# A change to a kernel

A Trainium2 kernel in raw Bass. Each change is traced through the code before it is run; then its result is given, and at the end why.

## The inputs

From the reference program:

~~~python
kernel_name = 'mk_prb_d1_jaxref_r4_9d6eb3'
_drawn_inputs = setup_inputs
def setup_inputs(seed: int=0):
    np.random.seed(seed)
    _w = jnp.asarray
    def _L0_attn_setup():
        import jax, jax.numpy as jnp
        import numpy as np
        N_HEAD = 16
        MA_K = 0.02
        LEAKY_SLOPE = 0.02
        NEG_INF = -1000000000.0
        def _heads(t, H):
            B, T, C = t.shape
            return t.reshape(B, T, H, C // H).transpose(0, 2, 1, 3)
        key = jax.random.key(seed)
        k1, k2, k3, k4 = jax.random.split(key, 4)
        B, T, C = (2, 512, 256)
        x = jax.random.normal(k1, (B, T, C), dtype=jnp.float32)
        s = 1.0 / np.sqrt(C)
        W_attn = jax.random.normal(k2, (C, 2 * C), dtype=jnp.float32) * s
        W_k2 = jax.random.normal(k3, (C, C), dtype=jnp.float32) * s
        W_proj = jax.random.normal(k4, (C, C), dtype=jnp.float32) * s
        return {'x': x, 'W_attn': W_attn, 'W_k2': W_k2, 'W_proj': W_proj}
    _L0_attn_in = _L0_attn_setup()
    def _L0_ffn_setup():
        import jax, jax.numpy as jnp
        import numpy as np
        DIM = 256
        def _reference_tuple_inner(x, W_r, W_k, W_v, mu_r, mu_k):
            B, T, C = x.shape
            x_prev = jnp.concatenate([jnp.zeros((B, 1, C), x.dtype), x[:, :-1, :]], axis=1)
            xr = mu_r * x + (1.0 - mu_r) * x_prev
            xk = mu_k * x + (1.0 - mu_k) * x_prev
            r = jax.nn.sigmoid(jnp.einsum('btc,dc->btd', xr, W_r))
            k = jnp.einsum('btc,dc->btd', xk, W_k)
            k_act = jnp.square(jax.nn.relu(k))
            out = r * jnp.einsum('btc,dc->btd', k_act, W_v)
            new_state = x[:, -1, :]
            return (out, new_state)
        key = jax.random.key(seed)
        ks = jax.random.split(key, 6)
        B, T, C = (8, 512, DIM)
        x = jax.random.normal(ks[0], (B, T, C), dtype=jnp.float32)
        s = 1.0 / np.sqrt(C)
        W_r = jax.random.uniform(ks[1], (C, C), jnp.float32, -s, s)
        W_k = jax.random.uniform(ks[2], (C, C), jnp.float32, -s, s)
        W_v = jax.random.uniform(ks[3], (C, C), jnp.float32, -s, s)
        mu_r = jax.random.uniform(ks[4], (C,), jnp.float32)
        mu_k = jax.random.uniform(ks[5], (C,), jnp.float32)
        return {'x': x, 'W_r': W_r, 'W_k': W_k, 'W_v': W_v, 'mu_r': mu_r, 'mu_k': mu_k}
    _L0_ffn_in = _L0_ffn_setup()
    _d = {'L0_attn_x': _L0_attn_in['x'], 'L0_attn_W_attn': _L0_attn_in['W_attn'], 'L0_attn_W_k2': _L0_attn_in['W_k2'], 'L0_attn_W_proj': _L0_attn_in['W_proj'], 'L0_ffn_W_r': _L0_ffn_in['W_r'], 'L0_ffn_W_k': _L0_ffn_in['W_k'], 'L0_ffn_W_v': _L0_ffn_in['W_v'], 'L0_ffn_mu_r': _L0_ffn_in['mu_r'], 'L0_ffn_mu_k': _L0_ffn_in['mu_k']}
    _x0 = _d['L0_attn_x']
    _d['L0_attn_x'] = jax.random.normal(jax.random.fold_in(jax.random.key(seed), 1), (4, 2048, 256), dtype=_x0.dtype)
    del _x0
    return _d
def setup_inputs(seed=0):
    import zlib
    import numpy as np
    out = dict(_drawn_inputs(seed))
    spreads = {}
    factors = {'L0_attn_W_k2': 64.0,
     'L0_ffn_W_r': 8.0,
     'L0_ffn_W_k': 8.0,
     'L0_ffn_W_v': 8.0,
     'L0_ffn_mu_r': 8.0,
     'L0_ffn_mu_k': 8.0,
     'L0_attn_W_attn': 8.0,
     'L0_attn_W_proj': 6.532}
    for name, (base, spread) in spreads.items():
        noise = np.random.default_rng([zlib.crc32(name.encode()), seed]).standard_normal(out[name].shape)
        drawn = base * np.exp(spread * noise) if base else spread * noise
        out[name] = jnp.asarray(drawn.astype(out[name].dtype))
    for name, factor in factors.items():
        out[name] = (out[name] * factor).astype(out[name].dtype)
    return out
~~~

## The kernel

This version passes the check below. Parts that the changes do not touch are left out, as marked.

~~~python
import concourse.bass as bass
from concourse import mybir
from contextlib import ExitStack
FP32 = mybir.dt.float32
BF16 = mybir.dt.bfloat16
ALU = mybir.AluOpType
ACT = mybir.ActivationFunctionType
AX = mybir.AxisListType
B, T, C = 4, 2048, 256
H = 16
D = C // H
P = 128
CB = C // P
CH = 512
NTILE = B * T // P
TPC = CH // P
CPB = T // CH
TPB = T // P
QH = 4
QPB = H // QH
NQ = B * QPB
PAD = 32
NS = 3
SCALE = 1.0 / float(D) ** 0.5
MA_K, SLOPE, EPS = 0.02, 0.02, 1e-5
MASKED = -1.0e30
Q_PARTS = (0, 1, 2, 0, 1, 0)
K_PARTS = (0, 0, 0, 1, 1, 2)
SR = D * len(Q_PARTS)
MR = SR + NS
START = 16
def at(i, count=1):
    return slice(i, i + count) if isinstance(i, int) else bass.ds(i, count)
class Scratch:
    def __init__(self, nc):
        def dram(name, shape, dt):
            return nc.dram_tensor(name, shape, dt, kind="Internal").ap()
        self.xn = dram("xn_scratch", [B * T + 1, C], FP32)
# ... lines 39 to 43 left out
        self.qa = dram("qa_scratch", [B, CB, P, T], FP32)
        self.ka = dram("ka_scratch", [B * T, C], FP32)
        self.res = dram("res_scratch", [B * T, C], FP32)
        self.y = dram("y_scratch", [NQ, P, T], FP32)
def project_stage(nc, ap, scr):
    with ExitStack() as ctx:
        def sb(name, shape, dt=FP32):
            return ctx.enter_context(nc.sbuf_tensor(name, shape, dt))
# ... lines 52 to 64 stand in the diff
        w_ffn = [sb(f"w_ffn{i}", [P, CB, C]) for i in range(3)]
        w_ffn_t = [sb(f"w_ffn_t{i}", [P, CB, C]) for i in range(3)]
        mu = sb("mu", [P, 2, CB])
        eps = sb("eps", [P, 1])
        zrow = sb("zrow", [1, C])
        ident = sb("p_ident", [P, P])
        xn = [sb(f"xn{i}", [P, TPC, C]) for i in range(2)]
        vpad = [sb(f"vpad{i}", [P, TPC, H, PAD]) for i in range(2)]
# ... lines 73 to 79 left out
        ka = sb("ka", [P, TPC, C])
        rgate = sb("rgate", [P, TPC, C])
        apart = sb("apart", [P, 2, CB, NS, CH], BF16)
        arest = [sb(f"arest{i}", [P, CB, CH]) for i in range(2)]
        krelu = sb("krelu", [P, CB, CH])
# ... lines 85 to 105 stand in the diff
        xnt_copied = loop_sem("xnt_copied")
        edge_done = loop_sem("edge_done")
        diff_done = loop_sem("diff_done")
# ... lines 109 to 129 left out
        rv_done = loop_sem("rv_done")
# ... lines 131 to 136 left out
        apart_stored = loop_sem("apart_stored")
        res_stored = loop_sem("res_stored")
        gate = sem("p_gate")
# ... lines 140 to 226 stand in the diff
                        n = b * CPB + c
                        cur, prev = xnt[c % 2], xnt[(c + 1) % 2]
# ... lines 229 to 238 left out
                        for use, dst, free in ((1, xk, kt_done), (0, xr, r_done)):
                            dve.wait_ge(free, START + n * 2)
                            for k in range(CB):
                                nc.vector.scalar_tensor_tensor(
                                    out=dst[:, k, :], in0=diff[:, k, :], scalar=mu[:, use, k:k + 1],
                                    in1=cur[:, k, 0:CH], op0=ALU.mult, op1=ALU.add).then_inc(mixed, 1)
# ... lines 245 to 263 left out
                        for m in range(CB):
                            dve.wait_ge(ahi_done, START + n * 3 + m + 2)
                            nc.vector.tensor_tensor(arest[1][:, m, :], bank[6 + m][:, :], apart[:, 1, m, 0, :],
                                                    ALU.subtract).then_inc(arest_done, 1)
                        for i in range(2):
# ... lines 269 to 286 stand in the diff
            @block.tensor
            def _(pe):
                def transpose_chunk(c, n):
                    pe.wait_ge(xn_done, START + n * TPC + TPC)
                    pe.wait_ge(relu_done, START + n * 2)
                    for k in range(CB):
                        for j in range(TPC):
                            last = nc.tensor.transpose(bank[k][:, P * j:P * (j + 1)],
                                                       xn[c % 2][:, j, P * k:P * (k + 1)], ident[:, :])
                        last.then_inc(xt_done, 1)
                def batch(b, last_batch):
                    for c in range(CPB):
# ... lines 299 to 301 left out
                        for m in range(4):
                            pe.wait_ge(gate_done if m < 2 else rv_done, START + n * 2)
# ... lines 304 to 341 left out
                        for u in range(2):
                            for j in range(2):
                                t0 = P * (2 * u + j)
                                for k in range(CB):
# ... lines 346 to 351 stand in the diff
                batch(B - 1, True)
            @block.scalar
            def _(act):
                def copy_xnt(c, n):
                    act.wait_ge(mixed, START + n * 4 - 4)
                    act.wait_ge(edge_done, START + n)
                    for k in range(CB):
# ... lines 359 to 364 stand in the diff
                        act.wait_ge(part_stored, START + n * 16 * 8)
                        act.wait_ge(qan_stored, START + n * 16)
                        act.wait_ge(arest_done, START + n * 3 - 2)
                        for m in range(4):
                            act.wait_ge(qk_done, START + n * 4 + m + 1)
                            nc.scalar.activation(part[:, m, 0, :], bank[2 + m][:, :], ACT.Copy).then_inc(hi_done, 1)
# ... lines 371 to 382 left out
                        nc.scalar.activation(apart[:, 0, :, 0, :], qan[:, :, :], ACT.Copy).then_inc(ahi_done, 1)
                        act.wait_ge(kact_done, START + n * 2)
                        for m in range(CB):
                            act.wait_ge(kt_done, START + n * 2 + m + 1)
                            nc.scalar.activation(krelu[:, m, :], bank[m][:, :], ACT.Relu).then_inc(relu_done, 1)
                        act.wait_ge(rv_done, START + n * 2)
                        for u in range(2):
                            act.wait_ge(r_done, START + n * 2 + u + 1)
                            nc.scalar.activation(rgate[:, 2 * u:2 * u + 2, :].rearrange("p a c -> p (a c)"),
                                                 bank[2 + u][:, :], ACT.Sigmoid).then_inc(gate_done, 1)
                        for m in range(CB):
                            act.wait_ge(kat_done, START + n * 2 + m + 1)
                            nc.scalar.activation(apart[:, 1, m, 0, :], bank[6 + m][:, :],
                                                 ACT.Copy).then_inc(ahi_done, 1)
                        if not (last and c == CPB - 1):
                            copy_xnt(c + 1, n + 1)
                        for i in range(2):
# ... lines 400 to 411 stand in the diff
                        pool.wait_ge(xn_done, START + n * TPC + TPC)
                        pool.wait_ge(v_stored[c % 2], START + (b * 2 + c // 2) * 16 * QPB)
                        pool.sem_inc(gate, 1)
                        nc.gpsimd.tensor_copy(vpad[c % 2][:, :, :, 0:D].rearrange("p j h d -> p (j h) d"),
                                              xn[c % 2][:, :, :].rearrange("p j (h d) -> p (j h) d", d=D)
                                              ).then_inc(vpad_done, 1)
                        pool.wait_ge(part_stored, START + n * 16 * 8)
                        for m in range(4):
                            pool.wait_ge(rest_done, START + n * 4 + m + 1)
                            pool.sem_inc(gate, 1)
                            nc.gpsimd.tensor_copy(part[:, m, 1, :], rest[m % 2][:, :]).then_inc(mid_done, 1)
                            pool.wait_ge(mid_done, START + n * 4 + m + 1)
                            nc.gpsimd.tensor_tensor(part[:, m, 2, :], rest[m % 2][:, :], part[:, m, 1, :],
                                                    ALU.subtract).then_inc(low_done, 1)
                        pool.wait_ge(v_done, START + n * 2)
                        for m in range(CB):
                            pool.wait_ge(relu_done, START + n * 2 + m + 1)
                            nc.gpsimd.tensor_tensor(kact[:, m, :], krelu[:, m, :], krelu[:, m, :],
                                                    ALU.mult).then_inc(kact_done, 1)
            @block.sync
# ... lines 432 to 437 stand in the diff
                        ts = slice(CH * c, CH * (c + 1))
                        sp.wait_ge(xn_done, START + n * TPC + TPC)
                        sp.dma_start(rows(scr.xn, n), xn[c % 2][:, :, :]).then_inc(xn_stored[c % 2], 16)
                        sp.wait_ge(vpad_done, START + n + 1)
                        for qd in range(QPB):
                            sp.dma_start(scr.v[at(b * QPB + qd), ts, :].rearrange("a (j p) w -> p (a j) w", p=P),
                                         vpad[c % 2][:, :, QH * qd:QH * (qd + 1), :].rearrange("p j h w -> p j (h w)")
# ... lines 445 to 456 left out
                        sp.dma_start(rows(scr.ka, n), ka[:, :, :]).then_inc(ka_stored, 16)
                        for i, dst in enumerate((scr.qa_part, scr.ka_part)):
                            sp.wait_ge(alow_done, START + n * 2 + i + 1)
                            for m in range(CB):
                                sp.dma_start(dst[at(b), :, P * m:P * (m + 1), ts].rearrange("a s r t -> (a r) s t"),
# ... lines 462 to 467 stand in the diff
                sp.wait_ge(part_stored, START + NC * 16 * 8)
                sp.wait_ge(qan_stored, START + NC * 16)
# ... lines 470 to 472 left out
def attention_stage(nc, scr):
    NK = T // P
    BUFS = 3
# ... lines 476 to 478 left out
    VQ = 2
    SEGS = CPB
# ... lines 481 to 487 left out
    def width(u):
        i, _, seg = u
# ... lines 490 to 497 left out
    with ExitStack() as ctx:
        def sb(name, shape, dt=FP32):
            return ctx.enter_context(nc.sbuf_tensor(name, shape, dt))
        def sem(name):
            return ctx.enter_context(nc.semaphore(name))
        qst = [sb(f"qst{i}", [P, QH, T], BF16) for i in range(BUFS)]
        kst = [sb(f"kst{i}", [P, QH, T], BF16) for i in range(BUFS)]
# ... lines 505 to 507 left out
        pmax = sb("pmax", [P, NK * QH, SEGS])
# ... lines 509 to 512 left out
        ident = sb("a_ident", [P, P], BF16)
        mask_kq = sb("mask_kq", [P, P], BF16)
        mask_qk = sb("mask_qk", [P, P], BF16)
        score = [ctx.enter_context(nc.psum_tensor(f"score{i}", [P, 2, CH], FP32)) for i in range(2)]
# ... lines 517 to 522 stand in the diff
            return loop_sems[-1]
        q_loaded = [loop_sem(f"q_loaded{i}") for i in range(BUFS)]
        v_loaded = [loop_sem(f"v_loaded{i}") for i in range(BUFS)]
        m_loaded = [loop_sem(f"m_loaded{i}") for i in range(BUFS)]
# ... lines 527 to 530 left out
        exp_done = loop_sem("exp_done")
        pv_done = loop_sem("pv_done")
# ... lines 533 to 560 stand in the diff
                for s in range(1, BUFS + 1):
                    step(r, s, True, True)
            step(NQ // BUFS, NQ % BUFS, False, True)
        def filled(r, s):
            return r + s // BUFS + 1
        with nc.Block() as block:
            @block.sync
            def _(sp):
                def load(n, buf):
# ... lines 570 to 577 left out
                    for i in range(VQ):
                        some = slice(NK // VQ * i, NK // VQ * (i + 1))
# ... lines 580 to 582 left out
                def store(n, c):
                    sp.wait_ge(acc_copied, START + (n - 1) * CPB + c + 1)
# ... lines 585 to 591 left out
                def step(r, s, more):
                    n = r * BUFS + s
                    sp.wait_ge(pv_done, START + (n - 1) * NB)
                    if more:
                        load(n + 1, (s + 1) % BUFS)
                    for c in range(CPB - 1):
# ... lines 598 to 603 stand in the diff
                with sp.Fori(0, (NQ - 1) // BUFS - 1) as r:
                    for s in range(1, BUFS + 1):
                        step(r, s, True)
                for s in range(1, BUFS + 1):
                    step((NQ - 1) // BUFS - 1, s, s < BUFS)
                for c in range(CPB):
                    store(NQ, c)
                for i in range(2):
                    sp.wait_ge(y_stored[i], START + NQ * CPB // 2 * 16)
            @block.tensor
            def _(pe):
# ... lines 615 to 626 left out
                def turn(r, s):
# ... lines 628 to 631 left out
                    pe.sem_inc(gate, 1)
# ... lines 633 to 651 left out
                def product(r, s, b):
# ... lines 653 to 657 left out
                    if j == 0:
                        pe.wait_ge(acc_copied, START + m * CPB + c)
                    for h in range(QH):
                        p = prob[(2 * (NB * (s - 1) + b) + h // 2) % (2 * PAIRS)]
                        last = nc.tensor.matmul(acc[PAD * h:PAD * (h + 1), cut(c, j):CH],
                                                v[:, j, PAD * h:PAD * (h + 1)], p[:, h % 2, 0:wd],
                                                start=(j == 0), stop=(j == TPC * (c + 1) - 1))
                    last.then_inc(pv_done, 1)
                def step(r, s, peaks, main):
# ... lines 667 to 676 stand in the diff
                    for b in range(NB):
                        todo = quota[b] - done if peaks else 0
                        gap = [todo // 3 + (todo % 3 > x) for x in range(3)]
                        for x in range(3):
# ... lines 681 to 684 left out
                            for _ in range(gap[x]):
                                peak(r, s, done)
                                done += 1
# ... lines 688 to 695 stand in the diff
                    if not main:
                        return
                    m = r * BUFS + s - 1
                    for b, (c, j) in enumerate(blocks):
                        wd = CH - cut(c, j)
                        act.wait_ge(pv_done, START + m * NB + b - PAIRS + 1)
                        for half in range(2):
                            p = prob[(2 * (NB * (s - 1) + b) + half) % (2 * PAIRS)]
                            act.wait_ge(scored, START + m * 2 * NB + 2 * b + half + 1)
                            nc.scalar.activation(p[:, :, 0:wd], score[half][:, :, 0:wd], ACT.Exp,
                                                 scale=SCALE).then_inc(exp_done, 1)
                        if c and j == 0:
                            copy_sums(m, c - 1, b)
                    copy_sums(m, CPB - 1, NB)
                def copy_sums(m, c, products):
                    act.wait_ge(pv_done, START + m * NB + products)
                    act.wait_ge(y_stored[c % 2], START + (m * (CPB // 2) + c // 2) * 16)
                    nc.scalar.activation(yt[c % 2][:, :], acc[:, :], ACT.Copy).then_inc(acc_copied, 1)
                steps(act, step)
            @block.vector
            def _(dve):
                def step(r, s, peaks, main):
                    if not peaks:
                        return
                    n = r * BUFS + s
                    for w, u in enumerate(units):
                        i, h, seg = u
                        dve.wait_ge(peak_scored, START + n * NU + w + 1)
                        if w == 0:
                            dve.wait_ge(nmax_done, START + n * 5)
                        nc.vector.tensor_reduce(pmax[:, NK * h + i, seg:seg + 1],
                                                slot[(NU * s + w) % SLOTS][:, 0:width(u)], AX.X,
                                                ALU.max).then_inc(peak_read, 1)
                    dve.wait_ge(peak_read, START + n * NU + NU - 1)
                    nc.vector.tensor_reduce(nmax[:, :], pmax[:, :, :], AX.X, ALU.max, negate=True
                                            ).then_inc(nmax_done, 1)
                    dve.wait_ge(nmax_done, START + n * 5 + 1)
                    nc.vector.tensor_copy(npart[:, 0, :], nmax[:, :]).then_inc(nmax_done, 1)
                    dve.wait_ge(nmax_done, START + n * 5 + 2)
                    nc.vector.tensor_tensor(nrest[:, :], nmax[:, :], npart[:, 0, :], ALU.subtract
                                            ).then_inc(nmax_done, 1)
                    dve.wait_ge(nmax_done, START + n * 5 + 3)
                    nc.vector.tensor_copy(npart[:, 1, :], nrest[:, :]).then_inc(nmax_done, 1)
                    dve.wait_ge(nmax_done, START + n * 5 + 4)
                    nc.vector.tensor_tensor(npart[:, 2, :], nrest[:, :], npart[:, 1, :], ALU.subtract
                                            ).then_inc(nmax_done, 1)
                    dve.wait_ge(peak_scored, START + n * NU + NU)
                    back = (s - 1) % BUFS
                    fills = r + (s - 1) // BUFS + 1
                    dve.wait_ge(m_loaded[back], START + 16 * NS * fills)
# ... lines 746 to 752 stand in the diff
    NI = TILES * B
    STEPS = TPB // TILES
    OUTS = 4
    GH = P // D
    items = [(2 * half + one, t) for half in range(B // 2) for t in range(TILES) for one in range(2)]
    closes = [t == TILES - 1 for _, t in items]
    FIRST = 1 + 2 * len(Q_PARTS)
    THEN = 4
    with ExitStack() as ctx:
        def sb(name, shape, dt=FP32):
            return ctx.enter_context(nc.sbuf_tensor(name, shape, dt))
        def sem(name):
            return ctx.enter_context(nc.semaphore(name))
        w_proj = sb("w_proj", [P, CB, C])
        ident = sb("m_ident", [P, P])
# ... lines 768 to 773 left out
        kst = [sb(f"m_kst{i}", [P, H, TILES * P], BF16) for i in range(B)]
# ... lines 775 to 792 left out
        consts = sem("m_consts")
        w_loaded = sem("m_w_loaded")
        gate = sem("m_gate")
        loop_sems = []
        def loop_sem(name):
            loop_sems.append(sem(name))
            return loop_sems[-1]
        loaded = [loop_sem(f"m_loaded{i}") for i in range(B)]
        rest_loaded = [loop_sem(f"m_rest_loaded{i}") for i in range(B)]
# ... lines 802 to 822 left out
        with nc.Block() as block:
            @block.sync
            def _(sp):
# ... lines 826 to 836 left out
                def load_rest(r, b):
# ... lines 838 to 840 left out
                    sp.dma_start(vnext[b][:, :, :], tokens(scr.xn, row + 1)).then_inc(rest_loaded[b], 16)
                    sp.dma_start(qa[b][:, :, :], scr.qa[b, :, :, columns(r)].rearrange("k p t -> p k t")
                                 ).then_inc(rest_loaded[b], 16)
                    sp.dma_start(ka[b][:, :, :], tokens(scr.ka, row)).then_inc(rest_loaded[b], 16)
                    sp.dma_start(res[b][:, :, :], tokens(scr.res, row)).then_inc(rest_loaded[b], 16)
# ... lines 846 to 852 left out
                def step(r, first, last):
                    for k in range(NI):
                        m = r * NI + k
                        if closes[k] and not last:
                            sp.wait_ge(a_done, START + m * QPB + QPB)
                            sp.sem_inc(gate, 1)
                            sp.wait_ge(yt_done, START + m + 1)
                            sp.sem_inc(gate, 1)
# ... lines 861 to 866 left out
                for s in loop_sems:
                    sp.sem_inc(s, START)
                for b in range(B):
                    load(0, b)
                    load_rest(0, b)
                    if b == 0:
                        sp.dma_start(w_proj[:, :, :], ap["w_proj"].rearrange("(k p) n -> p k n", p=P)
                                     ).then_inc(w_loaded, 16)
# ... lines 875 to 883 left out
            def _(pe):
# ... lines 885 to 976 left out
                pe.wait_ge(consts, CONSTS)
                pe.wait_ge(w_loaded, 16)
# ... lines 979 to 987 left out
            def _(pool):
                nc.gpsimd.memset(ident[:, :], 0.0).then_inc(consts, 1)
                nc.gpsimd.memset(strict[:, :], 1.0).then_inc(consts, 1)
                nc.gpsimd.memset(own[:, :], 1.0).then_inc(consts, 1)
                for i in range(2):
                    nc.gpsimd.memset(e[i][:, :, :], 0.0).then_inc(consts, 1)
                pool.wait_ge(consts, 5)
                nc.gpsimd.affine_select(out=ident[:, :], in_=ident[:, :], compare_op=ALU.not_equal, fill=1.0,
                                        base=0, pattern=[[-1, P]], channel_multiplier=1).then_inc(consts, 1)
                nc.gpsimd.affine_select(out=strict[:, :], in_=strict[:, :], compare_op=ALU.is_gt, fill=0.0,
                                        base=0, pattern=[[1, P]], channel_multiplier=-1).then_inc(consts, 1)
                rows = own[:, :].rearrange("p (g h) -> p g h", g=CB)
                nc.gpsimd.affine_select(out=rows, in_=rows, compare_op=ALU.is_ge, fill=0.0,
                                        base=0, pattern=[[0, CB], [-D, GH]], channel_multiplier=1).then_inc(consts, 1)
                pool.wait_ge(consts, 8)
                nc.gpsimd.affine_select(out=rows, in_=rows, compare_op=ALU.is_ge, fill=0.0,
                                        base=D - 1, pattern=[[0, CB], [D, GH]],
                                        channel_multiplier=-1).then_inc(consts, 1)
                for b in range(B):
                    nc.gpsimd.memset(state[b][:, :], 0.0).then_inc(consts, 1)
# ... lines 1008 to 1015 left out
                def keep(r, k):
# ... lines 1017 to 1019 left out
                    nc.gpsimd.tensor_tensor(state[items[k][0]][:, :], state[items[k][0]][:, :], snew[k % 2][:, :],
                                            ALU.add).then_inc(state_done, 1)
                pool.wait_ge(consts, CONSTS)
# ... lines 1023 to 1032 left out
            def _(act):
                def back(r, k):
                    m = r * NI + k
                    act.wait_ge(o_done, START + m + 1)
                    act.wait_ge(z_done, START + m - 1)
                    nc.scalar.activation(y2t[k % 2][:, :], obank[:, :, :].rearrange("p q t -> p (q t)"),
                                         ACT.Copy).then_inc(y2t_done, 1)
                def both(r, k):
                    m = r * NI + k
                    act.wait_ge(w_done, START + m + 1)
                    act.wait_ge(p_done, START + m - 1)
                    nc.scalar.activation(ysumt[k % 2][:, :, :].rearrange("p g t -> p (g t)"), zbank[:, 0:C],
                                         ACT.Copy).then_inc(ysumt_done, 1)
                def step(r, first):
                    for k in range(NI):
                        if not (first and k == 0):
                            both(r + (k - 1) // NI, (k - 1) % NI)
                        back(r, k)
                step(0, True)
                with act.Fori(1, STEPS) as r:
                    step(r, False)
                both(STEPS - 1, NI - 1)
            @block.vector
            def _(dve):
                def attention(r, k):
# ... lines 1058 to 1060 left out
                    nc.vector.reciprocal(den[k % 2][:, :], sums[:, :, D]).then_inc(den_done, 1)
# ... lines 1062 to 1064 left out
                    nc.vector.tensor_tensor(y[k % 2][:, :, :], sums[:, :, 0:D],
                                            den[k % 2][:, :].unsqueeze(2).to_broadcast([P, H, D]),
                                            ALU.mult).then_inc(y_done, 1)
                def masks(r, k):
                    m = r * NI + k
                    dve.wait_ge(o_done, START + m - 1)
                    for a in range(QPB):
                        dve.wait_ge(a_done, START + m * QPB + a + 1)
                        nc.vector.tensor_tensor(am[k % 2][:, a, :, :], abank[a][:, :, :],
                                                strict[:, :].unsqueeze(1).to_broadcast([P, QH, P]),
                                                ALU.mult).then_inc(am_done, 1)
                def carried(r, k):
# ... lines 1077 to 1080 left out
                    nc.vector.tensor_tensor(yi[k % 2][:, :, :], kbank[:, 0:C].rearrange("p (h d) -> p h d", d=D),
                                            y[k % 2][:, :, :], ALU.add).then_inc(yi_done, 1)
# ... lines 1083 to 1123 left out
def build(nc, x, w_attn, w_k2, w_proj, w_r, w_k, w_v, mu_r, mu_k, out):
    ap = dict(x=x, w_attn=w_attn, w_k2=w_k2, w_proj=w_proj, w_r=w_r, w_k=w_k, w_v=w_v,
              mu_r=mu_r, mu_k=mu_k, out=out)
    scr = Scratch(nc)
# ... lines 1128 to 1151 left out
~~~

## The check

Each version is built for the chip and then run in the instruction-level simulator with its race detector on. The run must end, and the outputs must be finite and agree with the reference within bounds. A version can fail by a data race, a semaphore race, a deadlock, NaN or inf, wrong values, a read of memory that it has not written, or a refusal by the build. The simulator fills memory that was never written with NaN and refuses most reads of bytes that still belong to an earlier tile. The race detector takes semaphore waits and drains, with what follows from them, as order. Queue order serves between TensorE's matmuls and transposes, except in the row-tile case below; on another engine it does not order a compute instruction's write after an earlier compute instruction's read, whatever the distance. It also counts as data races, when nothing orders them, two engines on one PSUM bank and 32-partition quadrant, reads included; two matmuls from different row tiles of one tiling mode into one bank and quadrant; and two Pool instructions in which different Q7 cores both read or both write the same 16 partitions, the cores being counted from each operand's start partition. A wait on an engine's compute instruction covers its earlier compute instructions. Most reads of SBUF or PSUM bytes last written under another tensor's name are refused, padding included.

## Change 1, to the kernel above

~~~diff
--- before.py
+++ after.py
@@ -52,13 +52,14 @@
         def sem(name):
             return ctx.enter_context(nc.semaphore(name))
         x_all = sb("x_all", [P, NTILE, C])
-        stats = sb("stats", [P, NTILE, 6])
-        mv = sb("mv", [P, NTILE, 2])
-        var = sb("var", [P, NTILE])
-        std = sb("std", [P, NTILE])
-        inv = sb("inv", [P, NTILE])
-        t1 = sb("t1", [P, NTILE])
-        t2 = sb("t2", [P, NTILE])
+        stats = sb("stats", [P, TPB, 6])
+        mean = sb("mean", [P, NTILE])
+        mv = sb("mv", [P, TPB, 2])
+        var = sb("var", [P, TPB])
+        std = sb("std", [P, TPB])
+        inv = sb("inv", [P, TPB])
+        t1 = sb("t1", [P, TPB])
+        t2 = sb("t2", [P, TPB])
         rstd = sb("rstd", [P, NTILE])
         w_attn = sb("w_attn", [P, CB, 2 * C])
         w_k2 = sb("w_k2", [P, CB, C])
@@ -85,21 +86,22 @@
         kact = sb("kact", [P, CB, CH])
         res = sb("res", [P, TPC, C])
         bank = [ctx.enter_context(nc.psum_tensor(f"pbank{i}", [P, CH], FP32)) for i in range(8)]
-        x_loaded = [sem(f"x_loaded{b}") for b in range(B)]
+        x_loaded = [sem(f"x_loaded{c}") for c in range(CPB)]
+        x_rest_loaded = sem("x_rest_loaded")
         w_loaded = sem("w_loaded")
         consts = sem("p_consts")
         zeroed = sem("p_zeroed")
         wt_done = sem("wt_done")
         wt_copied = sem("wt_copied")
-        stat_done = sem("stat_done")
-        mv_done = sem("mv_done")
-        chain = sem("rstd_chain")
-        std_done = sem("std_done")
         tail_stored = sem("tail_stored")
         loop_sems = []
         def loop_sem(name):
             loop_sems.append(sem(name))
             return loop_sems[-1]
+        stat_done = loop_sem("stat_done")
+        mv_done = loop_sem("mv_done")
+        std_done = loop_sem("std_done")
+        chain = loop_sem("rstd_chain")
         xn_done = loop_sem("xn_done")
         vpad_done = loop_sem("vpad_done")
         xt_done = loop_sem("xt_done")
@@ -140,87 +142,39 @@
         NC = B * CPB
         x_rows = ap["x"].rearrange("b (n p) c -> p (b n) c", p=P)
         with nc.Block() as block:
-            @block.sync
-            def _(sp):
-                for s in loop_sems:
-                    sp.sem_inc(s, START)
-                for b in range(B):
-                    sp.dma_start(x_all[:, TPB * b:TPB * (b + 1), :],
-                                 x_rows[:, TPB * b:TPB * (b + 1), :]).then_inc(x_loaded[b], 16)
-                sp.wait_ge(zeroed, 1)
-                sp.dma_start(scr.xn[B * T:B * T + 1, :], zrow[:, :]).then_inc(tail_stored, 16)
-                sp.wait_ge(tail_stored, 16)
-            @block.gpsimd
-            def _(pool):
-                nc.gpsimd.memset(zrow[:, :], 0.0).then_inc(zeroed, 1)
-                nc.gpsimd.memset(ident[:, :], 0.0).then_inc(consts, 1)
-                nc.gpsimd.memset(eps[:, :], EPS).then_inc(consts, 1)
-                for i in range(2):
-                    nc.gpsimd.memset(vpad[i][:, :, :, :], 0.0).then_inc(consts, 1)
-                pool.wait_ge(consts, 4)
-                nc.gpsimd.affine_select(out=ident[:, :], in_=ident[:, :], compare_op=ALU.not_equal, fill=1.0,
-                                        base=0, pattern=[[-1, P]], channel_multiplier=1).then_inc(consts, 1)
-                for i in range(2):
-                    nc.gpsimd.memset(vpad[i][:, :, :, D:D + 1], 1.0).then_inc(consts, 1)
-            @block.scalar
-            def _(act):
-                act.dma_start(w_attn[:, :, :], ap["w_attn"].rearrange("(k p) n -> p k n", p=P)).then_inc(w_loaded, 16)
-                act.dma_start(w_k2[:, :, :], ap["w_k2"].rearrange("(k p) n -> p k n", p=P)).then_inc(w_loaded, 16)
-                for i, name in enumerate(("w_r", "w_k", "w_v")):
-                    act.dma_start(w_ffn[i][:, :, :],
-                                  ap[name].rearrange("(k p) n -> p k n", p=P)).then_inc(w_loaded, 16)
-                with nc.allow_non_contiguous_dma(reason="256 mixing weights, one per partition"):
-                    for i, name in enumerate(("mu_r", "mu_k")):
-                        act.dma_start(mu[:, i, :], ap[name].rearrange("(k p) -> p k", p=P)).then_inc(w_loaded, 16)
-                for i in range(3):
-                    for k in range(CB):
-                        act.wait_ge(wt_done, CB * i + k + 1)
-                        nc.scalar.activation(w_ffn_t[i][:, k, :], bank[CB * i + k][:, 0:C],
-                                             ACT.Copy).then_inc(wt_copied, 1)
-                act.wait_ge(mv_done, NTILE)
-                act.wait_ge(consts, 5)
-                nc.scalar.activation(std[:, :], mv[:, :, 1], ACT.Sqrt, bias=eps[:, :]).then_inc(std_done, 1)
-                act.wait_ge(w_loaded, 16 * 7)
-            @block.tensor
-            def _(pe):
-                pe.wait_ge(w_loaded, 16 * 7)
-                pe.wait_ge(consts, 5)
-                for i in range(3):
-                    for k in range(CB):
-                        for m in range(CB):
-                            last = nc.tensor.transpose(bank[CB * i + k][:, P * m:P * (m + 1)],
-                                                       w_ffn[i][:, m, P * k:P * (k + 1)], ident[:, :])
-                        last.then_inc(wt_done, 1)
             @block.vector
             def _(dve):
-                for b in range(B):
-                    dve.wait_ge(x_loaded[b], 16)
-                    for n in range(TPB * b, TPB * (b + 1)):
-                        nc.vector.bn_stats(stats[:, n, :], x_all[:, n, :]).then_inc(stat_done, 1)
-                for n in range(NTILE):
-                    dve.wait_ge(stat_done, n + 1)
-                    nc.vector.bn_aggr(mv[:, n, :], stats[:, n, :]).then_inc(mv_done, 1)
-                dve.wait_ge(mv_done, NTILE)
-                nc.vector.tensor_scalar(var[:, :], mv[:, :, 1], EPS, None, ALU.add).then_inc(chain, 1)
-                dve.wait_ge(std_done, 1)
-                nc.vector.reciprocal(inv[:, :], std[:, :]).then_inc(chain, 1)
-                dve.wait_ge(chain, 2)
-                nc.vector.tensor_tensor(t1[:, :], inv[:, :], inv[:, :], ALU.mult).then_inc(chain, 1)
-                dve.wait_ge(chain, 3)
-                nc.vector.tensor_tensor(t2[:, :], t1[:, :], var[:, :], ALU.mult).then_inc(chain, 1)
-                dve.wait_ge(chain, 4)
-                nc.vector.tensor_scalar(t1[:, :], t2[:, :], -0.5, 1.5, ALU.mult, ALU.add).then_inc(chain, 1)
-                dve.wait_ge(chain, 5)
-                nc.vector.tensor_tensor(rstd[:, :], t1[:, :], inv[:, :], ALU.mult).then_inc(chain, 1)
-                dve.wait_ge(chain, 6)
-        with nc.Block() as block:
-            @block.vector
-            def _(dve):
+                def statistics(b, some):
+                    for j in some:
+                        i = at(b * TPB + j)
+                        nc.vector.bn_stats(stats[:, j, :],
+                                           x_all[:, i, :].rearrange("p a c -> p (a c)")).then_inc(stat_done, 1)
+                    for j in some:
+                        dve.wait_ge(stat_done, START + b * TPB + j + 1)
+                        dve.sem_inc(gate, 1)
+                        nc.vector.bn_aggr(mv[:, j, :], stats[:, j, :]).then_inc(mv_done, 1)
+                def deviation(b):
+                    some = at(b * TPB, TPB)
+                    dve.wait_ge(mv_done, START + b * TPB + TPB)
+                    nc.vector.tensor_scalar(var[:, :], mv[:, :, 1], EPS, None,
+                                            ALU.add).then_inc(chain, 1)
+                    dve.wait_ge(std_done, START + b + 1)
+                    nc.vector.reciprocal(inv[:, :], std[:, :]).then_inc(chain, 1)
+                    dve.wait_ge(chain, START + b * 7 + 2)
+                    nc.vector.tensor_tensor(t1[:, :], inv[:, :], inv[:, :], ALU.mult).then_inc(chain, 1)
+                    dve.wait_ge(chain, START + b * 7 + 3)
+                    nc.vector.tensor_tensor(t2[:, :], t1[:, :], var[:, :], ALU.mult).then_inc(chain, 1)
+                    dve.wait_ge(chain, START + b * 7 + 4)
+                    nc.vector.tensor_scalar(t1[:, :], t2[:, :], -0.5, 1.5, ALU.mult, ALU.add).then_inc(chain, 1)
+                    dve.wait_ge(chain, START + b * 7 + 5)
+                    nc.vector.tensor_tensor(rstd[:, some], t1[:, :], inv[:, :], ALU.mult).then_inc(chain, 1)
+                    nc.vector.tensor_copy(mean[:, some], mv[:, :, 0]).then_inc(chain, 1)
+                    dve.wait_ge(chain, START + b * 7 + 7)
                 def normalise(c, tile0):
                     for j in range(TPC):
                         i = at(tile0 + j)
                         nc.vector.tensor_scalar(xn[c % 2][:, j, :], x_all[:, i, :].rearrange("p a c -> p (a c)"),
-                                                mv[:, i, 0:1].rearrange("p a c -> p (a c)"), rstd[:, i],
+                                                mean[:, i], rstd[:, i],
                                                 ALU.subtract, ALU.mult).then_inc(xn_done, 1)
                 def batch(b, last):
                     for c in range(CPB):
@@ -269,18 +223,30 @@
                             dve.wait_ge(amid_done, START + n * 2 + i + 1)
                             nc.vector.tensor_tensor(apart[:, i, :, 2, :], arest[i][:, :, :], apart[:, i, :, 1, :],
                                                     ALU.subtract).then_inc(alow_done, 1)
+                        if not last and c < CPB - 1:
+                            if c == 0:
+                                dve.wait_ge(x_rest_loaded, 16 * (B - 1))
+                            b1 = b + 1
+                            statistics(b1, range(TPB * c // (CPB - 1), TPB * (c + 1) // (CPB - 1)))
+                            if c == CPB - 2:
+                                deviation(b1)
                         dve.wait_ge(res_stored, START + n * 16)
                         for u in range(2):
                             dve.wait_ge(v_done, START + n * 2 + u + 1)
                             dve.wait_ge(gate_done, START + n * 2 + u + 1)
-                            gate = rgate[:, 2 * u:2 * u + 2, :].rearrange("p a c -> p (a c)")
+                            gated = rgate[:, 2 * u:2 * u + 2, :].rearrange("p a c -> p (a c)")
                             out = res[:, 2 * u:2 * u + 2, :].rearrange("p a c -> p (a c)")
-                            nc.vector.tensor_tensor(out, bank[4 + u][:, :], gate, ALU.mult).then_inc(rv_done, 1)
+                            nc.vector.tensor_tensor(out, bank[4 + u][:, :], gated, ALU.mult).then_inc(rv_done, 1)
                             dve.wait_ge(rv_done, START + n * 2 + u + 1)
                             nc.vector.tensor_tensor(
                                 out, out, x_all[:, at(n * TPC + 2 * u, 2), :].rearrange("p a c -> p (a c)"),
                                 ALU.add).then_inc(res_done, 1)
+                for c in range(CPB):
+                    dve.wait_ge(x_loaded[c], 16)
+                    statistics(0, range(TPC * c, TPC * (c + 1)))
+                deviation(0)
                 normalise(0, 0)
+                dve.wait_ge(w_loaded, 16 * 7)
                 with dve.Fori(0, B - 1) as b:
                     batch(b, False)
                 batch(B - 1, True)
@@ -346,6 +312,15 @@
                                     last = nc.tensor.matmul(bank[4 + u][:, C * j:C * (j + 1)], kact[:, k, t0:t0 + P],
                                                             w_ffn_t[2][:, k, :], start=(k == 0), stop=(k == CB - 1))
                             last.then_inc(v_done, 1)
+                pe.wait_ge(w_loaded, 16 * 7)
+                pe.wait_ge(consts, 7)
+                for i in range(3):
+                    for k in range(CB):
+                        for m in range(CB):
+                            last = nc.tensor.transpose(bank[CB * i + k][:, P * m:P * (m + 1)],
+                                                       w_ffn[i][:, m, P * k:P * (k + 1)], ident[:, :])
+                        last.then_inc(wt_done, 1)
+                pe.wait_ge(wt_copied, 6)
                 transpose_chunk(0, 0)
                 with pe.Fori(0, B - 1) as b:
                     batch(b, False)
@@ -359,6 +334,11 @@
                         act.wait_ge(xt_done, START + n * CB + k + 1)
                         nc.scalar.activation(xnt[c % 2][:, k, 1:CH + 1], bank[k][:, :],
                                              ACT.Copy).then_inc(xnt_copied, 1)
+                def deviation(b):
+                    act.wait_ge(mv_done, START + b * TPB + TPB)
+                    act.wait_ge(chain, START + b * 7)
+                    nc.scalar.activation(std[:, :], mv[:, :, 1],
+                                         ACT.Sqrt, bias=eps[:, :]).then_inc(std_done, 1)
                 def batch(b, last):
                     for c in range(CPB):
                         n = b * CPB + c
@@ -400,12 +380,41 @@
                             act.wait_ge(arest_done, START + n * 3 + 2 * i + 1)
                             nc.scalar.activation(apart[:, i, :, 1, :], arest[i][:, :, :],
                                                  ACT.Copy).then_inc(amid_done, 1)
+                        if not last and c == CPB - 2:
+                            b1 = b + 1
+                            deviation(b1)
+                act.dma_start(w_attn[:, :, :], ap["w_attn"].rearrange("(k p) n -> p k n", p=P)).then_inc(w_loaded, 16)
+                act.dma_start(w_k2[:, :, :], ap["w_k2"].rearrange("(k p) n -> p k n", p=P)).then_inc(w_loaded, 16)
+                for i, name in enumerate(("w_r", "w_k", "w_v")):
+                    act.dma_start(w_ffn[i][:, :, :],
+                                  ap[name].rearrange("(k p) n -> p k n", p=P)).then_inc(w_loaded, 16)
+                with nc.allow_non_contiguous_dma(reason="256 mixing weights, one per partition"):
+                    for i, name in enumerate(("mu_r", "mu_k")):
+                        act.dma_start(mu[:, i, :], ap[name].rearrange("(k p) -> p k", p=P)).then_inc(w_loaded, 16)
+                for i in range(3):
+                    for k in range(CB):
+                        act.wait_ge(wt_done, CB * i + k + 1)
+                        nc.scalar.activation(w_ffn_t[i][:, k, :], bank[CB * i + k][:, 0:C],
+                                             ACT.Copy).then_inc(wt_copied, 1)
+                act.wait_ge(consts, 7)
+                deviation(0)
                 copy_xnt(0, 0)
                 with act.Fori(0, B - 1) as b:
                     batch(b, False)
                 batch(B - 1, True)
             @block.gpsimd
             def _(pool):
+                nc.gpsimd.memset(zrow[:, :], 0.0).then_inc(zeroed, 1)
+                nc.gpsimd.memset(ident[:, :], 0.0).then_inc(consts, 1)
+                nc.gpsimd.memset(eps[:, :], EPS).then_inc(consts, 1)
+                for i in range(2):
+                    nc.gpsimd.memset(vpad[i][:, :, :, :], 0.0).then_inc(consts, 1)
+                pool.wait_ge(consts, 4)
+                nc.gpsimd.affine_select(out=ident[:, :], in_=ident[:, :], compare_op=ALU.not_equal, fill=1.0,
+                                        base=0, pattern=[[-1, P]], channel_multiplier=1).then_inc(consts, 1)
+                for i in range(2):
+                    nc.gpsimd.memset(vpad[i][:, :, :, D:D + 1], 1.0).then_inc(consts, 1)
+                pool.wait_ge(consts, 7)
                 with pool.Fori(0, B) as b:
                     for c in range(CPB):
                         n = b * CPB + c
@@ -432,6 +441,17 @@
             def _(sp):
                 def rows(dram, n):
                     return dram[at(n * CH, CH), :].rearrange("(j p) c -> p j c", p=P)
+                for c in range(CPB):
+                    tiles = slice(TPC * c, TPC * (c + 1))
+                    sp.dma_start(x_all[:, tiles, :], x_rows[:, tiles, :]).then_inc(x_loaded[c], 16)
+                for s in loop_sems:
+                    sp.sem_inc(s, START)
+                sp.wait_ge(w_loaded, 16 * 7)
+                for b in range(1, B):
+                    tiles = slice(TPB * b, TPB * (b + 1))
+                    sp.dma_start(x_all[:, tiles, :], x_rows[:, tiles, :]).then_inc(x_rest_loaded, 16)
+                sp.wait_ge(zeroed, 1)
+                sp.dma_start(scr.xn[B * T:B * T + 1, :], zrow[:, :]).then_inc(tail_stored, 16)
                 with sp.Fori(0, B) as b:
                     for c in range(CPB):
                         n = b * CPB + c
@@ -462,6 +482,7 @@
                                              apart[:, i, m, :, :]).then_inc(apart_stored, 16)
                         sp.wait_ge(res_done, START + n * 2 + 2)
                         sp.dma_start(rows(scr.res, n), res[:, :, :]).then_inc(res_stored, 16)
+                sp.wait_ge(tail_stored, 16)
                 for i in range(2):
                     sp.wait_ge(xn_stored[i], START + NC // 2 * 16)
                     sp.wait_ge(v_stored[i], START + NC // 2 * 16 * QPB)
@@ -517,6 +538,7 @@
         acc = ctx.enter_context(nc.psum_tensor("acc", [P, CH], FP32))
         slot = [ctx.enter_context(nc.psum_tensor(f"slot{i}", [P, CH], FP32)) for i in range(SLOTS)]
         consts = sem("a_consts")
+        ones_done = sem("a_ones")
         loop_sems = []
         def loop_sem(name):
             loop_sems.append(sem(name))
@@ -533,28 +555,6 @@
         acc_copied = loop_sem("acc_copied")
         gate = sem("a_gate")
         y_stored = [loop_sem(f"y_stored{i}") for i in range(2)]
-        with nc.Block() as block:
-            @block.sync
-            def _(sp):
-                for s in loop_sems:
-                    sp.sem_inc(s, START)
-            @block.vector
-            def _(dve):
-                nc.vector.memset(pmax[:, :, :], -3.0e38).then_inc(consts, 1)
-                for i in range(BUFS):
-                    nc.vector.memset(kst[i][SR:MR, :, :], 1.0).then_inc(consts, 1)
-            @block.gpsimd
-            def _(pool):
-                nc.gpsimd.memset(ident[:, :], 0.0).then_inc(consts, 1)
-                nc.gpsimd.memset(mask_kq[:, :], 0.0).then_inc(consts, 1)
-                nc.gpsimd.memset(mask_qk[:, :], 0.0).then_inc(consts, 1)
-                pool.wait_ge(consts, BUFS + 4)
-                nc.gpsimd.affine_select(out=ident[:, :], in_=ident[:, :], compare_op=ALU.not_equal, fill=1.0,
-                                        base=0, pattern=[[-1, P]], channel_multiplier=1).then_inc(consts, 1)
-                nc.gpsimd.affine_select(out=mask_kq[:, :], in_=mask_kq[:, :], compare_op=ALU.is_ge, fill=MASKED,
-                                        base=0, pattern=[[1, P]], channel_multiplier=-1).then_inc(consts, 1)
-                nc.gpsimd.affine_select(out=mask_qk[:, :], in_=mask_qk[:, :], compare_op=ALU.is_ge, fill=MASKED,
-                                        base=0, pattern=[[-1, P]], channel_multiplier=1).then_inc(consts, 1)
         def steps(eng, step):
             step(0, 0, True, False)
             with eng.Fori(0, (NQ - 1) // BUFS) as r:
@@ -598,6 +598,8 @@
                         store(n, c)
                     rows(n, s % BUFS)
                     store(n, CPB - 1)
+                for s in loop_sems:
+                    sp.sem_inc(s, START)
                 load(0, 0)
                 load(1, 1)
                 rows(0, 0)
@@ -667,10 +669,12 @@
                     if peaks:
                         pe.wait_ge(q_loaded[s % BUFS], START + 16 * 2 * RQ * filled(r, s))
                     if not main:
+                        pe.wait_ge(consts, 7)
                         for w in range(len(units)):
                             peak(r, s, w)
                         turn(r, s)
                         return
+                    pe.wait_ge(ones_done, BUFS)
                     pe.wait_ge(m_loaded[(s - 1) % BUFS], START + 16 * NS * filled(r, s - 1))
                     pe.wait_ge(v_loaded[(s - 1) % BUFS], START + 16 * VQ * filled(r, s - 1))
                     done = 0
@@ -688,8 +692,24 @@
                         if peaks and b == turn_at:
                             turn(r, s)
                     product(r, s, NB - 1)
-                pe.wait_ge(consts, BUFS + 7)
                 steps(pe, step)
+            @block.gpsimd
+            def _(pool):
+                nc.gpsimd.memset(ident[:, :], 0.0).then_inc(consts, 1)
+                nc.gpsimd.memset(mask_qk[:, :], 0.0).then_inc(consts, 1)
+                nc.gpsimd.memset(mask_kq[:, :], 0.0).then_inc(consts, 1)
+                pool.wait_ge(consts, 4)
+                nc.gpsimd.affine_select(out=ident[:, :], in_=ident[:, :], compare_op=ALU.not_equal, fill=1.0,
+                                        base=0, pattern=[[-1, P]], channel_multiplier=1).then_inc(consts, 1)
+                nc.gpsimd.affine_select(out=mask_qk[:, :], in_=mask_qk[:, :], compare_op=ALU.is_ge, fill=MASKED,
+                                        base=0, pattern=[[-1, P]], channel_multiplier=1).then_inc(consts, 1)
+                nc.gpsimd.affine_select(out=mask_kq[:, :], in_=mask_kq[:, :], compare_op=ALU.is_ge, fill=MASKED,
+                                        base=0, pattern=[[1, P]], channel_multiplier=-1).then_inc(consts, 1)
+                pool.wait_ge(consts, 7)
+                for i in range(BUFS):
+                    if i:
+                        pool.wait_ge(ones_done, i)
+                    nc.gpsimd.memset(kst[i][SR:MR, :, :], 1.0).then_inc(ones_done, 1)
             @block.scalar
             def _(act):
                 def step(r, s, peaks, main):
@@ -746,7 +766,8 @@
                     nc.vector.tensor_copy(mrow[:, :, :].rearrange("p s t -> p (s t)"),
                                           slot[(NU * s + NU - 1) % SLOTS][:, :].bitcast(BF16)[0:NK * QH, 0:NS * P]
                                           ).then_inc(peak_read, 1)
-                dve.wait_ge(consts, BUFS + 7)
+                nc.vector.memset(pmax[:, :, :], -3.0e38).then_inc(consts, 1)
+                dve.wait_ge(consts, 7)
                 steps(dve, step)
 def mix_stage(nc, ap, scr):
     TILES = 2
~~~

### Trace

1. Hunks in order.
 - Project buffers: `stats`, `mv`, `var`, `std`, `inv`, `t1`, `t2` shrink from NTILE=64 to TPB=16 columns; `mean` [P,64] is new; `rstd` stays 64 wide.
 - Semaphores: `x_loaded` is per chunk, `x_rest_loaded` is new, and the four statistics semaphores become loop semaphores.
 - The setup Block is gone. DVE gets `statistics(b, some)` and `deviation(b)`; `normalise` reads `mean[:, i]`.
 - DVE batch computes the next batch's statistics at c=0..2; the view `gate` becomes `gated`.
 - PE, ACT, Pool and SP take their setup work inline; the `tail_stored` wait moves to SP's end.
 - Attention: `ones_done` is new, the setup Block is gone, SP adds START inline, and Pool makes masks and the ones rows. DVE fills `pmax`.

2. Waits removed with the first Block: its end barrier ordered START, weights, `ident`, `eps`, `vpad`, `mu`, `zrow` and `rstd` before everything. Each needs a replacement.
 - Weights: PE has `wait_ge(w_loaded, 16 * 7)` against seven DMAs, 112.
 - `mu`: DVE waits 112 before `batch`.
 - `ident`: PE waits `consts` 7. Pool increments are 1+1+2+1+2=7, the total exactly.
 - `eps`: ACT waits `consts` 7 before `deviation(0)`.
 - `vpad`: Pool waits 7 before its loop; the ones columns come after `wait_ge(consts, 4)`, which covers both zero memsets.
 - `zrow`: `zeroed` before the DMA, `tail_stored` at the end, before the mix stage's `row + 1` loads.

3. Can START, now unordered with other engines, make a semaphore race? `stat_done`: four `bn_stats` run, then the wait is 17. Without START the value is at most 4, so 17 needs the 16 and the first increment, whichever lands last. `mv_done`: the wait is 32 = 16 + 16 `bn_aggr`, all needed. `chain`: ACT's first wait is 16, while DVE can add only 1 before `std_done` holds it (the reciprocal needs std). `mixed`: ACT's first wait is 12 with at most 4 others. `xn_done`: 20 = 16 + 4. `arest_done`: 14 against 3. For DMA semaphores, the loop-semaphore transfers printed are on SP, after its `sem_inc`. No printed first wait can be met with START missing.

4. Batch 0 by hand. c=0: wait `x_loaded[0]`, tiles 0..3; up to c=3, tiles 12..15. `deviation(0)`: wait `mv_done` 32, `var` gives chain 17; `std_done` 17; `inv` 18; wait 18; `t1` 19; wait 19; `t2` 20; wait 20; `t1` rewritten 21; wait 21; `rstd` 22, `mean` 23; wait 23. Every read-after-write on DVE has a semaphore wait, and the `t1` rewrite follows the wait covering `t2`'s read. `normalise(0, 0)` comes after 23.

5. First trip, b=0 producing b1=1. Ranges are 16*c//3: 0..4, 5..9, 10..15, sixteen tiles. At j=0, wait `stat_done` 16+16+1=33, reached with this batch's first increment. Is any slot of the shared 16 overwritten too early?
 - `stats`: the earlier `bn_aggr` reads finished at `mv_done` 32.
 - `mv`: readers were `var` and the `mean` copy (chain 23) and ACT's Sqrt (`std_done` 17), all waited on.
 - `std`: ACT waits chain 16+7=23 before rewriting it, which covers the reciprocal.
 - `inv`, `t1`, `t2`, `var`: last readers are covered by 23.
 Could chain 23 be met by batch 1's `var` in place of batch 0's last increment? DVE waited 23 itself first.
 Last trip b=2: b1=3, `stat_done` reaches 80 and chain 44. `batch(B - 1, True)` skips both.

6. `x_all`: rest tiles come by three DMAs on one semaphore; DVE waits 48, the full sum, at c==0 before tile 16. Writes to tiles 16..63 beside reads of 0..15 touch separate bytes. Batch 0's `res` additions read tiles already waited on.

7. Deadlock at c=2? DVE stands in `deviation(b1)` waiting `std_done`. ACT reaches its own `deviation` after `copy_xnt(c + 1, n + 1)` and the `amid` pair. Those need `arest_done` (DVE, before the insertion), and `xt_done`, which needs `xn_done` and `relu_done`. The position of `normalise` for the next chunk is in left-out lines; the DVE text after the insertion is printed whole and does not contain it, so it comes earlier. ACT's `rv_done` wait is START+2n, the previous chunk. No cycle appears in printed lines. At startup ACT issues the weight DMAs first, PE transposes, ACT copies, then Sqrt; DVE's statistics need only SP. This drains.

8. PSUM at setup: PE fills banks 0..5, `wt_done` 1..6; ACT reads bank CB*i+k only after its count. PE's `wait_ge(wt_copied, 6)` stands before bank 0 is rewritten and before `w_ffn_t` is read. ACT reading one bank while PE writes another is not a collision.

9. Names and operands. `statistics` needs `gate` to be the semaphore `p_gate`; the rename to `gated` keeps the two meanings apart. `p_gate` has no printed wait. `mean[:, i]` and `rstd[:, i]` are both FP32 [P,1] pointer scalars, and two pointer scalars must share a dtype, as the Trainium skill's page on scalar operands says. New register-offset uses are `bn_stats` input and the `rstd`/`mean` outputs; the Trainium skill does not say that such forms are barred. Space falls: 48 columns x 52 bytes saved against 256 added.

10. Attention constants. `pmax` 1 plus three Pool memsets = 4, then three selects = 7. Pool waits 4, and PE (first step) and DVE wait 7, each an exact total. DVE issues `pmax` before its wait, so Pool is not stuck. `mask_qk` and `ident` precede the peaks; `mask_kq` is in the same 7.

11. Ones rows: SR=96, MR=99, so `kst[i][SR:MR]` is a Pool memset starting at partition 96. Core 0 by the start-partition count writes where core 6 wrote in the selects. The GPSIMD page of the Trainium skill says consecutive Pool instructions are no barrier between cores. `pool.wait_ge(consts, 7)` closes that, and `ones_done` i separates the memsets. PE waits `ones_done` 3 in every main step. Do the initial peaks read those rows? Their lines are left out; they run before `m_loaded`, so the matching `qst` rows do not exist yet, which points to 96 rows. DMA loads of the other rows meet different partitions.

12. START in attention: SP adds it before `load(0, 0)`. `pv_done` waits slightly below 16 on ACT gate the exps that PE's products need, so products cannot supply that count. DVE's `nmax_done` 16 comes before any of its five increments.

13. Weighing: the riskiest accesses are the reused `mv`/`std` across batches, closed by `dve.wait_ge(chain, START + b * 7 + 7)` and ACT's `START + b * 7`, and the ones memset at partition 96, closed by `consts` 7. What remains uncertain is the left-out peak lines and the builder's treatment of more register expressions. The forecast is a pass.

Verdict before the run: it passes the check (chance of passing: 84 in 100).

### Result

The version passed the check.

## Why change 1 passed

A near version failed with a data race:

~~~text
RaceCondition: Serialization hazard (Pool instruction with Q7 core 6 writing SBUF partitions 96-111 then Pool instruction with Q7 core 0 writing SBUF partitions 96-111): the earlier instruction is Pool instruction #199 and engine Pool is only synchronized with Pool instructions through #196 when the current instruction issues; two Q7 cores both reading, or both writing, the same 16 SBUF partitions at the same time can corrupt data and hang the Pool engine (seen on trn2 hardware). Make the Pool engine wait for the earlier instruction's completion before it issues the current one.
Earlier instruction:
[cut]
~~~

From that version to this one:

~~~diff
--- before.py
+++ after.py
@@ -706,5 +706,8 @@
                 nc.gpsimd.affine_select(out=mask_kq[:, :], in_=mask_kq[:, :], compare_op=ALU.is_ge, fill=MASKED,
                                         base=0, pattern=[[1, P]], channel_multiplier=-1).then_inc(consts, 1)
+                pool.wait_ge(consts, 7)
                 for i in range(BUFS):
+                    if i:
+                        pool.wait_ge(ones_done, i)
                     nc.gpsimd.memset(kst[i][SR:MR, :, :], 1.0).then_inc(ones_done, 1)
             @block.scalar
~~~

The place most likely to break is Pool's new run in the attention stage. `mask_kq` and the other `affine_select` outputs start at partition 0, so Q7 core 6 writes partitions 96-111. `kst[i][SR:MR, :, :]` starts at `SR` = 16 × 6 = 96, and with cores counted from the start partition, core 0 writes there.

The near version had no wait between the selects and these memsets. Its message fits that: Pool was synchronized only through #196, the earlier instruction was #199, and core 6 met core 0 on partitions 96-111. Likely #196 is the last mask memset, covered by `pool.wait_ge(consts, 4)`. Likely #199 is the `mask_kq` select and the later instruction the first `kst` memset.

`pool.wait_ge(consts, 7)` closes it: `pmax` plus three mask memsets give 4, and three selects give 7, so the total needs the last select. The rule about two cores is in the message. The Trainium skill's GPSIMD page adds that consecutive Pool instructions are no barrier between cores. `pool.wait_ge(ones_done, i)` orders the later memsets, which all start at 96; whether it was needed is not run.

Elsewhere, reuse of the shortened statistics buffers holds through `dve.wait_ge(chain, START + b * 7 + 7)` and ACT's `act.wait_ge(chain, START + b * 7)`.

On a chip. No chip run of this version is shown, and a pass in the simulator leaves that open.

The trace in hindsight. The forecast was right. Step 11 decided it: it found core 0 against core 6 at partition 96 and closed it with `pool.wait_ge(consts, 7)`, the line whose absence the near run exposes. Recounted: `consts` 7 in both stages, chain 23 after batch 0's statistics and 44 after batch 3's (computed in trip b=2), `stat_done` 80, ranges 0..4, 5..9, 10..15. Step 11 on the initial peaks and step 7 on `normalise` rested on left-out lines; step 12 on `pv_done` argued without working out its values. The pass settles, for the simulator, the peaks' reads, the absence of a deadlock and the builder's acceptance of the register-offset operands.

To carry over. When Pool setup is moved or merged so that a memset starting at a nonzero partition follows full-height Pool writes, count the Q7 cores from each operand's start partition and look for a wait on the last earlier instruction's completion.
